# A change to a kernel

A Trainium2 kernel in raw Bass. Each change is traced through the code before it is run; then its result is given, and at the end why.

## The inputs

The reference program's inputs, by name, type and shape:

~~~text
x: float32 [16, 128, 256]
ctx_1024: float32 [16, 128, 256]
L0_attn_Wq: float32 [256, 1024]
L0_attn_Wk: float32 [256, 1024]
L0_attn_Wv: float32 [256, 1024]
L0_attn_Wg: float32 [256, 1024]
L0_attn_Wo: float32 [1024, 256]
L0_xattn_W: float32 [256, 256]
L0_ffn_gate_w: float32 [8, 256]
L0_ffn_down_w: float32 [8, 64, 256]
L0_ffn_down_b: float32 [8, 64]
L0_ffn_up_w: float32 [8, 256, 64]
L0_ffn_up_b: float32 [8, 256]
~~~

## The kernel

This version passes the check below. Parts that the changes do not touch are left out, as marked.

~~~python
from contextlib import ExitStack
import numpy as np
import concourse.bass as bass
from concourse import mybir
P = 128
F32 = mybir.dt.float32
F32R = mybir.dt.float32r
U32 = mybir.dt.uint32
ALU = mybir.AluOpType
ACT = mybir.ActivationFunctionType
AX = mybir.AxisListType.X
LN_EPS = 1e-5
# ... lines 13 to 15 left out
BLOCK = 32
OUTER = LEVELS - 1
# ... lines 18 to 20 left out
def shape_constants(sequences):
# ... lines 22 to 27 left out
    lanes = np.stack([np.arange(P) % (P // 2), np.arange(P)], axis=1).astype(np.float32)
    return ident, owned, lanes
def decoder_kernel(nc, x, ctx, ctxT, wq, wk, wv, wg, wo, xwT, gateT, expert, up_b,
                   ident_c, owned_c, lanes_c, out):
    B, T, D = x.shape
    H = wq.shape[1] // P
    KC = D // P
    GB = 4
    NG = B // GB
    N = GB * T
    U = NG * H
    E = gateT.shape[1]
    BN = expert.shape[0] // E
    TOP_K = 2
    assert T == P and D == 256 and N == 512 and E == 8 and TOP_K * BN == P and H == 8
    with ExitStack() as stack:
        def sb(name, shape, dt=F32):
            return stack.enter_context(nc.sbuf_tensor(name, shape, dt))
        def bank(name):
            return stack.enter_context(nc.psum_tensor(name, [P, 512], F32))
        def sem(name):
            return stack.enter_context(nc.semaphore(name))
# ... lines 50 to 52 left out
        wo_sb = sb("wo_sb", [P, H, D])
        xw_sb = sb("xw_sb", [P, KC, D])
        gate_sb = sb("gate_sb", [P, KC, E])
        upb_sb = sb("upb_sb", [P, D])
        ident = sb("ident", [P, P])
        N_IN = GB * BLOCK
        owned = sb("owned", [P, INNER, N_IN])
# ... lines 60 to 66 stand in the diff
        ctxT_sb = sb("ctxT_sb", [P, KC, GB, T])
        stats = sb("stats", [P, GB, 6])
        mean_var = sb("mean_var", [P, GB, 2])
        var_eps = sb("var_eps", [P, GB])
        rstd = sb("rstd", [P, GB])
        xn = sb("xn", [P, GB, D])
# ... lines 73 to 76 left out
        states = sb("states", [P, 2 * OUTER + 5, N])
# ... lines 78 to 85 left out
        x_mid = sb("x_mid", [P, GB, D])
# ... lines 87 to 90 left out
        hidden = probs
# ... lines 92 to 95 left out
        pooled = sb("pooled", [P, KC, GB])
        gated = sb("gated", [P, KC, GB, E])
        logits = sb("logits", [P, GB, E])
        gate_max = sb("gate_max", [P, GB])
        gate_exp = sb("gate_exp", [P, GB, E])
        gate_sum = sb("gate_sum", [P, GB])
        top_val = sb("top_val", [P, GB, 8])
        top_idx = sb("top_idx", [P, GB, 8], U32)
        row_idx = sb("row_idx", [P, GB], U32)
# ... lines 105 to 107 left out
        weight_e = sb("weight_e", [P, GB])
        weight_col = sb("weight_col", [P, GB])
        sel = sb("sel", [P, GB, 2 * D + 1])
# ... lines 111 to 118 left out
        AT_NEAR, AT_FAR, AT_NORM = 0, 2 * BLOCK, 6 * BLOCK
        HALF = BLOCK // 2
        ROW = 3 * HALF
        w_hi, w_split, xT_hi, xT_lo = sem("w_hi"), sem("w_split"), sem("xT_hi"), sem("xT_lo")
        wk_in, wg_in, wq_in, wv_in = (sem(n) for n in ("wk_in", "wg_in", "wq_in", "wv_in"))
        w_in, c_in, ctx_in, ctxT_in, out_free = (
            sem(n) for n in ("w_in", "c_in", "ctx_in", "ctxT_in", "out_free"))
        sel_in = (sem("sel_in0"), sem("sel_in1"))
        x_in = (sem("x_in0"), sem("x_in1"))
        ident_in, consts_set = sem("ident_in"), sem("consts_set")
        g_mm, q_mm, k_mm, v_mm, norm_mm, level_mm, o_mm, oT_mm, wo_mm, tail_mm = (
            sem(n) for n in ("g_mm", "q_mm", "k_mm", "v_mm", "norm_mm", "level_mm", "o_mm", "oT_mm", "wo_mm",
                             "tail_mm"))
        alpha_set, q_set, q_sq_set, k_set, k_sq_set, carry_set, near_out, attnT_set, oT_set = (
            sem(n) for n in ("alpha_set", "q_set", "q_sq_set", "k_set", "k_sq_set", "carry_set", "near_out",
                             "attnT_set", "oT_set"))
        decayed, span_set, kept, norm_sq_set, v_set, o_set = (
            sem(n) for n in ("decayed", "span_set", "kept", "norm_sq_set", "v_set", "o_set"))
        rk_set, rq_set, ln_stat, ln_var, ln_rstd, ln_out = (
            sem(n) for n in ("rk_set", "rq_set", "ln_stat", "ln_var", "ln_rstd", "ln_out"))
        x2T_set, probs_set, probsT_set, x3T_set, keys_set, downT_set, gelu_set, gate_exp_set = (
            sem(n) for n in ("x2T_set", "probs_set", "probsT_set", "x3T_set", "keys_set", "downT_set", "gelu_set",
                             "gate_exp_set"))
        mid_set, row_stat, max_set, rsum_set, cross_set, pooled_set, gated_set, logits_in, gate_max_set, logits_set = (
            sem(n) for n in ("mid_set", "row_stat", "max_set", "rsum_set", "cross_set", "pooled_set", "gated_set",
# ... lines 144 to 149 stand in the diff
            i, h = divmod(n, H)
            t = i - 1
            found = []
            if place == "S" and h == 3 and t >= 0:
                found = [("scores", t, 0)]
            if place == "S" and h == 4 and t >= 0:
# ... lines 156 to 158 left out
            if place == "S" and h == 0 and 2 <= i < NG:
                found = [("hid", i - 2, 0)]
# ... lines 161 to 164 left out
            if place == "B" and h == 3 and i + 1 < NG:
                found = [("xT", i + 1, 0), ("xT", i + 1, 1)]
            if place == "S" and h == 6 and t >= 0:
                found = [("gate", t, 0)]
            if place == "A" and h in (6, 7):
                found = [("keys", i, h - 6)]
            if place == "B" and h == 7 and 0 <= t < NG - 2:
                found = [("downT", t, 0), ("downT", t, 1)]
            if place == "B" and h == 0 and 2 <= i < NG:
                found = [("up", i - 2, 0), ("up", i - 2, 1)]
            return found
        def fill_order():
            order = [("xT", 0, 0), ("xT", 0, 1), ("k", 0), ("g", 0), ("q", 0), ("k", 1)]
            for n in range(U):
# ... lines 179 to 183 left out
                    order.append(("oT", n - 2))
                if n + 2 < U:
                    order.append(("k", n + 2))
                order.extend(tail_slot(n, "A"))
                if n >= 1:
                    order.append(("o", n - 1))
# ... lines 190 to 196 stand in the diff
        FILL = {name: j for j, name in enumerate(ORDER)}
        TAIL = {}
        for name in ORDER:
            if len(name) == 3:
                TAIL[name] = len(TAIL) + 1
        def freed_by(name):
            kind, n = name[0], name[1]
            if len(name) == 2:
# ... lines 205 to 210 stand in the diff
                    "hid": (gelu_set, n + 1), "up": (out_set, pair)}[kind]
        def ring_of(name):
            return ring[FILL[name] % 4]
        NORMS = [("x", 0)]
        for i in range(NG):
            NORMS.extend([("mid", i - 1)] if i > 0 else [])
            NORMS.extend([("x", i + 1)] if i + 1 < NG else [])
            NORMS.extend([("cross", i - 1)] if i > 0 else [])
        NORM_AT = {name: j for j, name in enumerate(NORMS)}
# ... lines 220 to 229 stand in the diff
            return half_bank[b // 2][0][:, D * (b % 2):D * (b % 2) + D]
        def positive(engine, s, value):
            if value > 0:
                engine.wait_ge(s, value)
        def view(tensor, start, dims):
            whole = tensor[:]
            return bass.AP(whole.tensor, whole.offset + start, [list(whole.ap[0])] + dims)
# ... lines 237 to 246 left out
        def halves(l, w, decays):
            q, k = tile_q(l), tile_k(l)
            first, second = (q + w, k) if decays else (q, k + w)
            return view(states, first, [[second - first, 2], [2 * w, N // (2 * w)], [1, w]])
# ... lines 251 to 259 left out
        def _(sp):
# ... lines 261 to 275 left out
            for dst, src, s in ((stage_k, wk, wk_in), (stage_g, wg, wg_in), (stage_q, wq, wq_in),
                                (stage_v, wv, wv_in)):
                sp.dma_start(dst.rearrange("p (c n) -> p c n", c=KC),
                             src.rearrange("(c p) n -> p c n", p=P)).then_inc(s, 16)
            for dst, src in ((owned, owned_c), (lanes, lanes_c)):
                sp.dma_start(dst[:], src).then_inc(c_in, 16)
            sp.dma_start(wo_sb[:], wo.rearrange("(h p) n -> p h n", p=P)).then_inc(w_in, 16)
            load_x(1)
            for dst, src in ((xw_sb, xwT), (gate_sb, gateT)):
                sp.dma_start(dst[:], src.rearrange("(c p) n -> p c n", p=P)).then_inc(w_in, 16)
# ... lines 286 to 288 left out
            for i in range(1, NG):
                sp.wait_ge(tail_mm, TAIL["keys", i - 1, 1])
# ... lines 291 to 297 left out
                sp.wait_ge(tail_mm, TAIL["cross", i - 1, 1])
# ... lines 299 to 302 left out
            for m in range(2):
                sp.wait_ge(out_set, 2 * NG + m)
                sp.dma_start(out[B - 2 + m], last_rows[:, 2 + m]).then_inc(out_free, 16)
            sp.wait_ge(out_free, 16 * (2 * NG + 1))
        @block.gpsimd
        def _(pool):
# ... lines 309 to 313 left out
            def ln_power(name):
                at = NORM_AT[name]
                pool.wait_ge(ln_var, at + 1)
                nc.gpsimd.tensor_tensor(rstd[:], var_eps[:], neg_half[:, 0:GB], ALU.pow).then_inc(ln_rstd, 1)
            def reciprocal_norms(m):
# ... lines 319 to 321 left out
                if m + 2 < U:
                    nc.gpsimd.tensor_tensor(rnorm[:, m % 4, GB:2 * GB], norm_sq[:, GB:2 * GB],
                                            neg_half[:, GB:2 * GB], ALU.pow).then_inc(rk_set, 1)
# ... lines 325 to 327 left out
            def fetch_experts(t, sequences, k=0):
                pool.wait_ge(idx_set, t + 1 + k)
                if t < NG - 1:
                    positive(pool, out_set, 2 * t)
                else:
                    pool.wait_ge(tail_mm, TAIL["up", t - 1, k])
                for b in sequences:
                    nc.gpsimd.indirect_dma_start(
                        sel[:, b], None, expert,
                        bass.IndirectOffsetOnAxis(ap=row_idx[:, b:b + 1], axis=0)).then_inc(sel_in[b // 2], 16)
# ... lines 338 to 359 left out
            for z, step in ((0, 1), (1, 1), (0, 2), (1, 2)):
                pool.wait_ge(half_row[z], AT_VAR if step == 1 else AT_VAR2)
# ... lines 362 to 366 left out
        def _(act):
            def alpha_out(n):
                act.wait_ge(g_mm, n + 1)
                positive(act, decayed, OUTER * (n - 1) + 2 if n > 0 else 0)
                nc.scalar.activation(alpha[:], ring_of(("g", n))[:], ACT.Sigmoid).then_inc(alpha_set, 1)
            def q_out(n):
# ... lines 373 to 375 left out
                src = ring_of(("q", n))
                nc.scalar.copy(view(states, raw_q(n), ODD_LAST), view(src, 0, NATURAL)).then_inc(q_set, 1)
                positive(act, norm_mm, n + 1 if n > 0 else 0)
                nc.scalar.activation(squares[:, 0], src[:], ACT.Square).then_inc(q_sq_set, 1)
            def k_out(n):
# ... lines 381 to 384 left out
                src = ring_of(("k", n))
                nc.scalar.copy(states[:, RAW_K + n % 3], src[:]).then_inc(k_set, 1)
                positive(act, norm_mm, n)
                nc.scalar.activation(squares[:, 1], src[:], ACT.Square).then_inc(k_sq_set, 1)
            def carry_odd_k(n):
# ... lines 390 to 394 left out
                nc.scalar.copy(view(states, tile_k(1) + 1, [[2, N // 2]]),
                               view(states, raw_k(n) + 1, [[2, N // 2]])).then_inc(carry_set, 1)
# ... lines 397 to 423 left out
            def oT_out(n):
                act.wait_ge(oT_mm, n + 1)
                nc.scalar.copy(oT_sb[:, n % 2], ring_of(("oT", n))[:]).then_inc(oT_set, 1)
            def tail_to(dst, name, s):
                act.wait_ge(tail_mm, TAIL[name])
                nc.scalar.copy(dst, ring_of(name)[:]).then_inc(s, 1)
# ... lines 430 to 432 left out
            def probs_out(t):
                act.wait_ge(max_set, t + 1)
                src = ring_of(("scores", t, 0))
                for b in range(GB):
                    last = nc.scalar.activation(probs[:, b], src[:, T * b:T * b + T], ACT.Exp,
                                                bias=neg_max[:, b:b + 1], accum_out=prob_sum[:, b:b + 1])
                last.then_inc(probs_set, 1)
            def gate_exp_out(t, of=slice(0, GB), k=0):
                act.wait_ge(logits_set, t + 1 + k)
                nc.scalar.activation(gate_exp[:, of], logits[:, of], ACT.Exp).then_inc(gate_exp_set, 1)
            def downT_out(t, z):
                tail_to(downT[:, 2 * z:2 * z + 2].rearrange("p b c n -> p (b c n)"), ("downT", t, z), downT_set)
            def gelu(t):
# ... lines 446 to 452 stand in the diff
                i, h = divmod(n, H)
                t = i - 1
                at = (h, place)
                if at == (0, "early") and i >= 2:
                    gelu(i - 2)
                if t >= 0:
# ... lines 459 to 468 left out
                    if at == (6, "mid"):
                        gate_exp_out(t)
                if at == (3, "end") and i + 1 < NG:
# ... lines 472 to 474 left out
                if at == (7, "end") and 0 <= t < NG - 2:
# ... lines 476 to 516 left out
                    for l in range(3, INNER):
                        carry(n + 1, l)
                tail_part(n, "end")
            t = NG - 1
            expand_blocks(U - 1)
            oT_out(U - 2)
            expand_wide(U - 1)
# ... lines 524 to 530 stand in the diff
                               half_bank[z][1][:].rearrange("p (c n) -> p c n", c=KC)).then_inc(half_out[z], 1)
            def half_probs(z):
                act.wait_ge(half_row[z], AT_NEG_MAX)
                for m in range(2):
                    b = 2 * z + m
                    last = nc.scalar.activation(probs[:, b], half_bank[z][0][:, T * m:T * m + T], ACT.Exp,
                                                bias=neg_max[:, b:b + 1], accum_out=prob_sum[:, b:b + 1])
                last.then_inc(half_out[z], 1)
            def half_probsT(z):
                act.wait_ge(half_mm[z], MM_PT)
                nc.scalar.copy(probsT[:, 2 * z:2 * z + 2],
                               half_bank[z][1][:, 0:2 * T].rearrange("p (b t) -> p b t", b=2)).then_inc(half_out[z], 1)
            def half_gelu(z):
                act.wait_ge(half_mm[z], MM_HID)
                for m in range(2):
# ... lines 546 to 564 stand in the diff
            downT_out(t, 1)
            half_gelu(1)
        @block.vector
        def _(dve):
            def wait_first(s, value):
                dve.wait_ge(s, value)
                nc.vector.memset(scratch[:], 0.0)
            def ln_variance(name, src):
                at = NORM_AT[name]
                for b in range(GB):
                    last = nc.vector.bn_stats(stats[:, b], src[:, b])
# ... lines 576 to 582 left out
                nc.vector.tensor_scalar(var_eps[:], mean_var[:, :, 1], LN_EPS, None, ALU.add).then_inc(ln_var, 1)
            def ln_normalize(name, src, read):
                dve.wait_ge(ln_rstd, NORM_AT[name] + 1)
                if read is not None:
                    dve.wait_ge(tail_mm, TAIL[read])
                for b in range(GB):
                    last = nc.vector.tensor_scalar(xn[:, b], src[:, b], mean_var[:, b, 0:1], rstd[:, b:b + 1],
                                                   ALU.subtract, ALU.mult)
                last.then_inc(ln_out, 1)
            def decay(n, l):
# ... lines 593 to 597 left out
                if l < OUTER:
# ... lines 599 to 601 left out
                    nc.vector.tensor_tensor(halves(l, w, True), halves(l - 1, w, True), by, ALU.mult).then_inc(decayed, 1)
                else:
                    for operand, at, span in ((0, T - BLOCK, 2), (1, 0, 1)):
                        src, dst = (view(states, tile_q(m) + operand * N + at, [[T, GB], [1, BLOCK]])
# ... lines 606 to 617 left out
            def span_products(n):
                m = N // 2
                odd = view(alpha, 1, [[2, m]])
                nc.vector.tensor_tensor(odd, view(alpha, 0, [[2, m]]), odd, ALU.mult).then_inc(span_set, 1)
                for l in range(2, INNER + 1):
                    m = N // 2 ** l
                    src, at, step = (alpha, 1, 2) if l == 2 else (spans, span_at(l - 1), 1)
                    dve.wait_ge(span_set, INNER * n + l - 1)
                    nc.vector.tensor_tensor(spans[:, span_at(l):span_at(l) + m], view(src, at, [[2 * step, m]]),
                                            view(src, at + step, [[2 * step, m]]), ALU.mult).then_inc(span_set, 1)
            def q_decayed(n):
                dve.wait_ge(q_set, n + 1)
                dve.wait_ge(span_set, INNER * n + 1)
                nc.vector.tensor_tensor(view(states, tile_q(1), NATURAL), view(states, raw_q(n), ODD_LAST),
                                        view(alpha, 0, NATURAL), ALU.mult).then_inc(decayed, 1)
            def keep(n, k):
# ... lines 634 to 645 left out
                to = 2 ** k if k > 0 else 0
                nc.vector.copy_predicated(view(blocks, to, natural), view(owned, k * N_IN + to, natural).bitcast(U32),
                                          view(lo_bank, at, order)).then_inc(kept, 1)
# ... lines 649 to 659 left out
            def v_scaled(n):
                pair, half = n // 2, n % 2
                dve.wait_ge(v_mm, n + 1)
                dve.wait_ge(rk_set, 2 * pair + 2)
                positive(dve, o_mm, 2 * pair - 2)
                by = view(rnorm, (2 * pair - 2) % 4 * 8 + 4 + 2 * half, [[1, 2], [8, 2], [0, P]])
                nc.vector.tensor_tensor(v_sb[:, pair % 2, 2 * half:2 * half + 2],
                                        ring_of(("v", n))[:].rearrange("p (b h v) -> p b h v", b=2, h=2), by,
                                        ALU.mult).then_inc(v_set, 1)
            def o_scaled(n):
# ... lines 670 to 672 left out
                nc.vector.tensor_tensor(o_sb[:], ring_of(("o", n))[:].rearrange("p (b v) -> p b v", b=GB),
                                        rnorm[:, (n - 1) % 4, 0:GB].unsqueeze(2).broadcast_to([P, GB, P]),
                                        ALU.mult).then_inc(o_set, 1)
            def residual(t):
                positive(dve, out_free, 16 * 2 * t)
                dve.wait_ge(x_in[t % 2], 16 * (t // 2 + 1))
                for z in range(2):
                    dve.wait_ge(wo_mm, 2 * t + z + 1)
                    nc.vector.tensor_tensor(x_mid[:, 2 * z:2 * z + 2], accs[z][:].rearrange("p (b d) -> p b d", b=2),
                                            x_buf[:, t % 2, 2 * z:2 * z + 2], ALU.add).then_inc(mid_set, 1)
                dve.wait_ge(mid_set, 2 * t + 2)
            def scores_max(t):
                dve.wait_ge(tail_mm, TAIL["scores", t, 0])
                nc.vector.tensor_reduce(row_max[:], ring_of(("scores", t, 0))[:].rearrange("p (b t) -> p b t", b=GB),
                                        AX, ALU.max).then_inc(row_stat, 1)
                dve.wait_ge(row_stat, t + 1)
                nc.vector.tensor_scalar(neg_max[:], row_max[:], -1.0, None, ALU.mult).then_inc(max_set, 1)
            def probs_rsum(t):
                dve.wait_ge(probs_set, t + 1)
                nc.vector.reciprocal(prob_rsum[:], prob_sum[:]).then_inc(rsum_set, 1)
            def cross_residual(t):
                dve.wait_ge(rsum_set, t + 1)
                for z in range(2):
                    dve.wait_ge(tail_mm, TAIL["cross", t, z])
                    src = ring_of(("cross", t, z))
                    for m in range(2):
                        b = 2 * z + m
                        ins = nc.vector.scalar_tensor_tensor(
                            out=x_mid[:, b], in0=src[:, D * m:D * m + D], scalar=prob_rsum[:, b:b + 1],
                            in1=x_mid[:, b], op0=ALU.mult, op1=ALU.add)
                    ins.then_inc(cross_set, 1)
            def xT_lower(i):
                for c in range(KC):
                    dve.wait_ge(xT_hi, KC * i + c + 1)
                    nc.vector.tensor_tensor(xnT[:, i % 2, LO, c], ring_of(("xT", i, c))[:],
                                            xnT[:, i % 2, HI, c].bitcast(F32), ALU.subtract).then_inc(xT_lo, 1)
            def pool_rows(t):
                dve.wait_ge(x3T_set, KC * (t + 1))
                nc.vector.tensor_reduce(pooled[:], rowsT[:].rearrange("p c (b t) -> p c b t", b=GB), AX,
                                        ALU.add).then_inc(pooled_set, 1)
            def gate_products(t, of=slice(0, GB)):
                count = of.stop - of.start
                positive(dve, logits_in, t)
                nc.vector.tensor_tensor(gated[:, :, of], pooled[:, :, of].unsqueeze(3).broadcast_to([P, KC, count, E]),
                                        gate_sb[:].unsqueeze(2).broadcast_to([P, KC, count, E]),
                                        ALU.mult).then_inc(gated_set, 1)
            def gate_logits(t, of=slice(0, GB), k=0):
                count = of.stop - of.start
                dve.wait_ge(tail_mm, TAIL["gate", t, k])
                nc.vector.tensor_scalar(logits[:, of].rearrange("p b e -> p (b e)"),
                                        ring_of(("gate", t, k))[:, 0:count * E], 1.0 / T, None,
                                        ALU.mult).then_inc(logits_in, 1)
                dve.wait_ge(logits_in, t + 1 + k)
                nc.vector.tensor_reduce(gate_max[:, of], logits[:, of], AX, ALU.max).then_inc(gate_max_set, 1)
                dve.wait_ge(gate_max_set, t + 1 + k)
                nc.vector.tensor_tensor(logits[:, of], logits[:, of],
                                        gate_max[:, of].unsqueeze(2).broadcast_to([P, count, E]),
                                        ALU.subtract).then_inc(logits_set, 1)
            steps = [0]
            def link(ins, plain=False):
                ins.then_inc(small, 1)
                steps[0] += 1
                (wait_first if plain else dve.wait_ge)(small, steps[0])
            def choose(t, of=slice(0, GB), k=0):
                count = of.stop - of.start
                dve.wait_ge(gate_exp_set, t + 1 + k)
                link(nc.vector.tensor_reduce(gate_sum[:, of], gate_exp[:, of], AX, ALU.add))
                link(nc.vector.reciprocal(gate_sum[:, of], gate_sum[:, of]))
                link(nc.vector.tensor_tensor(gate_exp[:, of], gate_exp[:, of],
                                             gate_sum[:, of].unsqueeze(2).broadcast_to([P, count, E]), ALU.mult), True)
                for b in range(of.start, of.stop):
                    ins = nc.vector.max(top_val[:, b], gate_exp[:, b])
                link(ins, True)
                for b in range(of.start, of.stop):
                    ins = nc.vector.max_index(top_idx[:, b], top_val[:, b], gate_exp[:, b])
                link(ins)
                for z in range(2):
                    positive(dve, sel_in[z], 16 * 2 * t)
                for j in range(TOP_K):
                    of_k = slice(BN * j, BN * j + BN)
                    ins = nc.vector.tensor_scalar(row_idx[of_k, of], top_idx[of_k, of, j], float(BN), lanes[of_k, 0:1],
                                                  ALU.mult, ALU.add)
                ins.then_inc(idx_set, 1)
            def choice_weights(t, of=slice(0, GB)):
# ... lines 757 to 763 left out
                for j in range(TOP_K):
                    of_k = slice(BN * j, BN * j + BN)
                    nc.vector.tensor_copy(weight_col[of_k, of], top_w[of_k, of, j])
                link(nc.vector.tensor_tensor(weight_k[:, of], weight_k[:, of], top_w[:, of], ALU.mult))
                nc.vector.tensor_tensor(weight_e[:, of], weight_k[:, of, 0], weight_k[:, of, 1],
                                        ALU.add).then_inc(weight_e_set, 1)
            def weigh_up(t, of=slice(0, GB)):
                for z in range(2):
                    if of.start <= 2 * z < of.stop:
                        dve.wait_ge(sel_in[z], 16 * 2 * (t + 1))
                dve.wait_ge(weight_e_set, t + 1)
                up = sel[:, of, D:2 * D]
                nc.vector.tensor_tensor(up, up, weight_col[:, of].unsqueeze(2).broadcast_to([P, of.stop - of.start, D]),
                                        ALU.mult).then_inc(up_set, 1)
            def last_residual(t, of=(0, 1)):
                for z in of:
                    dve.wait_ge(tail_mm, TAIL["up", t, z])
                    two = slice(2 * z, 2 * z + 2)
                    nc.vector.tensor_tensor(x_mid[:, two], ring_of(("up", t, z))[:].rearrange("p (b d) -> p b d", b=2),
                                            x_mid[:, two], ALU.add).then_inc(out_set, 1)
# ... lines 784 to 827 left out
            def split_weights(k):
# ... lines 829 to 831 left out
                nc.vector.tensor_tensor(parts[:, LO].rearrange("p c n -> p (c n)"), whole, upper,
                                        ALU.subtract).then_inc(w_split, 1)
# ... lines 834 to 880 left out
            def done(ins, z):
                ins.then_inc(half_row[z], 1)
            def half_sum(z, step):
# ... lines 884 to 888 left out
                else:
                    dve.wait_ge(half_row[z], AT_RSUM)
                    for m in range(2):
                        b = 2 * z + m
                        ins = nc.vector.scalar_tensor_tensor(
                            out=last_rows[:, b], in0=half_bank[z][0][:, D * m:D * m + D], scalar=prob_rsum[:, b:b + 1],
                            in1=last_rows[:, b], op0=ALU.mult, op1=ALU.add)
                    done(ins, z)
            def half_variance(z, step):
                two = slice(2 * z, 2 * z + 2)
                dve.wait_ge(half_row[z], step)
                for b in (2 * z, 2 * z + 1):
                    ins = nc.vector.bn_stats(stats[:, b], last_rows[:, b])
                done(ins, z)
                dve.wait_ge(half_row[z], step + 1)
                for b in (2 * z, 2 * z + 1):
                    ins = nc.vector.bn_aggr(mean_var[:, b], stats[:, b])
                done(ins, z)
                dve.wait_ge(half_row[z], step + 2)
                done(nc.vector.tensor_scalar(var_eps[:, two], mean_var[:, two, 1], LN_EPS, None, ALU.add), z)
            def half_xn(z, count):
                dve.wait_ge(half_rstd[z], count)
                for b in (2 * z, 2 * z + 1):
                    ins = nc.vector.tensor_scalar(xn[:, b], last_rows[:, b], mean_var[:, b, 0:1], rstd[:, b:b + 1],
                                                  ALU.subtract, ALU.mult)
                done(ins, z)
            def half_max(z):
                two = slice(2 * z, 2 * z + 2)
                dve.wait_ge(half_mm[z], MM_SCORES)
                scores = half_bank[z][0][:, 0:2 * T].rearrange("p (b t) -> p b t", b=2)
                done(nc.vector.tensor_reduce(row_max[:, two], scores, AX, ALU.max), z)
                dve.wait_ge(half_row[z], AT_MAX)
                done(nc.vector.tensor_scalar(neg_max[:, two], row_max[:, two], -1.0, None, ALU.mult), z)
            def half_rsum(z):
# ... lines 923 to 932 stand in the diff
                nc.vector.tensor_tensor(last_rows[:, two], half_bank[0][0][:].rearrange("p (b d) -> p b d", b=2),
                                        last_rows[:, two], ALU.add).then_inc(out_set, 1)
                for m in range(2):
                    dve.wait_ge(half_mm[1], MM_UP + m)
                    nc.vector.tensor_tensor(last_rows[:, 2 + m], up_home(2 + m), last_rows[:, 2 + m],
                                            ALU.add).then_inc(out_set, 1)
            t = NG - 1
            pair = (slice(0, 2), slice(2, 4))
# ... lines 941 to 946 left out
            half_max(0)
            half_max(1)
            half_rsum(0)
            half_sum(0, AT_SUM2)
            half_variance(0, AT_SUM2)
            half_rsum(1)
# ... lines 953 to 973 stand in the diff
        def _(pe):
            mm = nc.tensor.matmul
            PARTS = ((HI, HI), (HI, LO), (LO, HI))
            filled = [0]
            def fill(name):
                j = filled[0]
                assert ORDER[j] == name
                filled[0] += 1
                if j >= 4:
                    s, value = freed_by(ORDER[j - 4])
                    pe.wait_ge(s, value)
                return ring[j % 4]
            def project(w, name):
                n = name[1]
                i, h = divmod(n, H)
                dst = fill(name)
                if h == 0:
                    pe.wait_ge(xT_lo, KC * (i + 1))
                for c in range(KC):
                    for k, (a, b) in enumerate(PARTS):
                        last = mm(dst[:], w[:, a, c, P * h:P * h + P], xnT[:, i % 2, b, c],
                                  start=(c == 0 and k == 0), stop=(c == KC - 1 and k == 2))
                return last
            def project_v(n):
                i, h = divmod(n, H)
                pair, half = h // 2, h % 2
                dst = fill(("v", n))
# ... lines 1001 to 1008 left out
            def block_products(left, right, queries, at, row, columns):
                for b in range(GB):
                    for r in range(T // BLOCK):
                        start = T * b + BLOCK * r
                        to = at + b * row
# ... lines 1014 to 1056 left out
            def norms(m):
# ... lines 1058 to 1062 left out
                for a in range(2):
                    if (a == 0 and m < -1) or (a == 1 and m + 2 >= U):
                        continue
                    for b in range(GB):
                        for r in range(T // BLOCK):
                            at, to = T * b + BLOCK * r, AT_NORM + GB * a + b
# ... lines 1069 to 1071 left out
            def attend(n):
                dst = fill(("o", n))
# ... lines 1074 to 1080 left out
            def attend_transposed(n):
                dst = fill(("oT", n))
# ... lines 1083 to 1086 left out
            def output_projection(n):
# ... lines 1088 to 1093 left out
                for b in range(GB):
# ... lines 1095 to 1097 left out
                    if h == H - 1 and m == 1:
                        last.then_inc(wo_mm if i < NG - 1 else half_mm[z], 1)
            def transposed(name):
                dst = fill(name)
# ... lines 1102 to 1105 left out
            def scores(t):
                dst = fill(("scores", t, 0))
# ... lines 1108 to 1114 left out
            def probs_transposed(t):
                dst = fill(("probsT", t, 0))
# ... lines 1117 to 1120 left out
            def cross(t, z):
                dst = fill(("cross", t, z))
# ... lines 1123 to 1128 left out
            def gate(t, of=slice(0, GB), k=0):
                dst = fill(("gate", t, k))
                pe.wait_ge(gated_set, t + 1 + k)
                count = of.stop - of.start
                for c in range(KC):
                    last = mm(dst[:, 0:count * E], ones[:].broadcast_to([P, P]),
                              gated[:, c, of].rearrange("p b e -> p (b e)"), start=(c == 0), stop=(c == KC - 1))
                return last
            def cross_keys(i, j):
                dst = fill(("keys", i, j))
                pe.wait_ge(ctxT_in, 16 * KC * (i + 1))
                for c in range(KC):
                    last = mm(dst[:], xw_sb[:, c, P * j:P * j + P], ctxT_sb[:, c].rearrange("p b t -> p (b t)"),
                              start=(c == 0), stop=(c == KC - 1))
                return last
            def down_transposed(t, z):
                dst = fill(("downT", t, z))
                pe.wait_ge(sel_in[z], 16 * 2 * (t + 1))
                for m in range(2):
                    for c in range(KC):
                        to = (KC * m + c) * P
                        last = nc.tensor.transpose(dst[:, to:to + P], sel[:, 2 * z + m, P * c:P * c + P], ident[:])
                return last
            def hidden_units(t):
                dst = fill(("hid", t, 0))
                pe.wait_ge(downT_set, 2 * (t + 1))
                for b in range(GB):
                    for c in range(KC):
                        last = mm(dst[:, T * b:T * b + T], downT[:, b, c], rowsT[:, c, T * b:T * b + T],
                                  start=(c == 0), stop=(c == KC - 1))
                return last
            def up_projection(t, z):
                dst = fill(("up", t, z))
                pe.wait_ge(gelu_set, t + 1)
                pe.wait_ge(up_set, t + 1)
                for m in range(2):
# ... lines 1165 to 1171 stand in the diff
                    kind, t, k = name
                    if kind in ("x2T", "xT", "x3T"):
                        pe.wait_ge(ln_out, NORM_AT[{"x2T": "mid", "xT": "x", "x3T": "cross"}[kind], t] + 1)
                        last = transposed(name)
                    elif kind == "scores":
                        last = scores(t)
                    elif kind == "probsT":
                        last = probs_transposed(t)
                    elif kind == "cross":
                        last = cross(t, k)
                    elif kind == "gate":
                        last = gate(t)
                    elif kind == "keys":
                        last = cross_keys(t, k)
                    elif kind == "downT":
                        last = down_transposed(t, k)
                    elif kind == "hid":
                        last = hidden_units(t)
                    else:
                        last = up_projection(t, k)
                    last.then_inc(tail_mm, 1)
# ... lines 1193 to 1195 left out
            for c in range(KC):
                transposed(("xT", 0, c)).then_inc(tail_mm, 1)
# ... lines 1198 to 1234 left out
            for z in range(2):
                down_transposed(t - 1, z).then_inc(tail_mm, 1)
            attend_transposed(U - 1)
            output_projection(U - 1)
            def half_transposed(z, step):
                pe.wait_ge(half_row[z], AT_XN if step == MM_X2T else AT_XN2)
                for c in range(KC):
                    for m in range(2):
                        to = 2 * T * c + T * m
                        last = nc.tensor.transpose(half_bank[z][1][:, to:to + T], xn[:, 2 * z + m, P * c:P * c + P],
                                                   ident[:])
                last.then_inc(half_mm[z], 1)
            def half_scores(z):
                pe.wait_ge(half_out[z], TO_X2T)
                for m in range(2):
                    b = 2 * z + m
                    for c in range(KC):
                        last = mm(half_bank[z][0][:, T * m:T * m + T], lastT[:, c, T * b:T * b + T], projT[:, c, b],
                                  start=(c == 0), stop=(c == KC - 1))
                last.then_inc(half_mm[z], 1)
            def half_probsT(z):
                pe.wait_ge(half_out[z], TO_PROBS)
                for m in range(2):
                    last = nc.tensor.transpose(half_bank[z][1][:, T * m:T * m + T], probs[:, 2 * z + m], ident[:])
                last.then_inc(half_mm[z], 1)
            def half_context(z):
                pe.wait_ge(half_out[z], TO_PT)
                for m in range(2):
# ... lines 1263 to 1270 stand in the diff
            half_scores(1)
            half_probsT(0)
# ... lines 1273 to 1285 stand in the diff
                for m in range(2):
                    b = 2 * z + m
                    if b == GB - 1:
                        pe.wait_ge(out_set, 2 * t)
                    mm(up_home(b), weight_e[:, b:b + 1].broadcast_to([P, P]), upb_sb[:],
                       start=(m == 0 or b == GB - 1), stop=False)
            def half_hidden(z):
                pe.wait_ge(downT_set, 2 * t + 1 + z)
                pe.wait_ge(half_out[z], TO_X3T)
                for m in range(2):
                    b = 2 * z + m
                    for c in range(KC):
                        last = mm(half_bank[z][1][:, T * m:T * m + T], downT[:, b, c], lastT[:, c, T * b:T * b + T],
                                  start=(c == 0), stop=(c == KC - 1))
                last.then_inc(half_mm[z], 1)
            def half_up(z):
                pe.wait_ge(up_set, t + 1 + z)
                for m in range(2):
                    b = 2 * z + m
                    pe.wait_ge(half_out[z], TO_GELU + m)
                    mm(up_home(b), hidden[:, b], sel[:, b, D:2 * D],
                       start=False, stop=(m == 1 or z == 1)).then_inc(half_mm[z], 1)
            down_transposed(t, 0).then_inc(tail_mm, 1)
# ... lines 1309 to 1311 left out
            down_transposed(t, 1).then_inc(tail_mm, 1)
# ... lines 1313 to 1315 left out
def kernel(x, ctx_1024, L0_attn_Wq, L0_attn_Wk, L0_attn_Wv, L0_attn_Wg, L0_attn_Wo, L0_xattn_W,
# ... lines 1317 to 1319 left out
    E, BN, D = L0_ffn_down_w.shape
    ident, owned, lanes = shape_constants(4)
# ... lines 1322 to 1342 left out
~~~

## The check

Each version is built for the chip and then run in the instruction-level simulator with its race detector on. The run must end, and the outputs must be finite and agree with the reference within bounds. A version can fail by a data race, a semaphore race, a deadlock, NaN or inf, wrong values, a read of memory that it has not written, or a refusal by the build. The simulator fills memory that was never written with NaN and refuses most reads of bytes that still belong to an earlier tile.

## Change 1, to the kernel above

~~~diff
--- before.py
+++ after.py
@@ -60,7 +60,7 @@
         lanes = sb("lanes", [P, 2])
         ones = sb("ones", [P, 1])
         scratch = sb("scratch", [P, 1])
-        warm = sb("warm", [P, 5])
+        warm = sb("warm", [P, 6])
         neg_half = sb("neg_half", [P, 8])
         x_buf = sb("x_buf", [P, 2, GB, D])
         ctx_sb = sb("ctx_sb", [P, GB, D])
@@ -144,6 +144,7 @@
                              "logits_in", "gate_max_set", "logits_set"))
         small, idx_set, weight_e_set, up_set, out_set = (
             sem(n) for n in ("small", "idx_set", "weight_e_set", "up_set", "out_set"))
+        pool_mm = sem("pool_mm")
         half_mm, half_out, half_row, half_rstd = (
             (sem(n + "0"), sem(n + "1")) for n in ("half_mm", "half_out", "half_row", "half_rstd"))
         def tail_slot(n, place):
@@ -190,7 +191,7 @@
                 order.extend(tail_slot(n, "B"))
             t = NG - 1
             order.extend([("oT", U - 2), ("o", U - 1), ("downT", t - 1, 0), ("downT", t - 1, 1), ("oT", U - 1),
-                          ("hid", t - 1, 0), ("up", t - 1, 0), ("gate", t, 0), ("up", t - 1, 1), ("gate", t, 1),
+                          ("hid", t - 1, 0), ("up", t - 1, 0), ("gate", t, 0), ("gate", t, 1), ("up", t - 1, 1),
                           ("downT", t, 0), ("downT", t, 1)])
             return order
         ORDER = fill_order()
@@ -205,6 +206,8 @@
                 return {"g": (alpha_set, n + 1), "q": (q_sq_set, n + 1), "k": (k_sq_set, n + 1), "v": (v_set, n + 1),
                         "o": (o_set, n + 1), "oT": (oT_set, n + 1)}[kind]
             pair = 2 * n + name[2] + 1
+            if kind == "gate" and n == NG - 1:
+                return idx_set, n + 1 + name[2]
             return {"xT": (xT_lo, pair), "x2T": (x2T_set, pair), "scores": (probs_set, n + 1),
                     "probsT": (probsT_set, n + 1), "cross": (cross_set, pair), "x3T": (x3T_set, pair),
                     "gate": (logits_in, n + 1 + name[2]), "keys": (keys_set, pair), "downT": (downT_set, pair),
@@ -220,10 +223,11 @@
         (MM_WO, MM_X2T, MM_SCORES, MM_PT, MM_AV, MM_X3T, MM_HID, MM_UP) = range(1, 9)
         (TO_X2T, TO_PROBS, TO_PT, TO_X3T, TO_GELU) = range(1, 6)
         (AT_MID, AT_STATS, AT_MEAN, AT_VAR, AT_XN, AT_MAX, AT_NEG_MAX, AT_RSUM,
-         AT_SUM2, AT_STATS2, AT_MEAN2, AT_VAR2, AT_XN2, AT_POOLED) = range(1, 15)
+         AT_SUM2, AT_STATS2, AT_MEAN2, AT_VAR2, AT_XN2) = range(1, 14)
         half_bank = ((acc0, lo_bank), (acc1, hi_bank))
         last_rows = x_buf[:, (NG - 1) % 2]
         lastT = states[:, 0:KC]
+        hidden_third = states[:, KC].rearrange("p (b t) -> p b t", b=GB)
         def up_home(b):
             if b == GB - 1:
                 return ring_of(("up", NG - 2, 1))[:, 0:D]
@@ -446,7 +450,7 @@
                 act.wait_ge(tail_mm, TAIL["hid", t, 0])
                 src = ring_of(("hid", t, 0))
                 for b in range(GB):
-                    last = nc.scalar.activation(hidden[:, b], src[:, T * b:T * b + T], ACT.Gelu,
+                    last = nc.scalar.activation((hidden_third if t == NG - 2 else hidden)[:, b], src[:, T * b:T * b + T], ACT.Gelu,
                                                 bias=sel[:, b, 2 * D:2 * D + 1])
                 last.then_inc(gelu_set, 1)
             def tail_part(n, place):
@@ -524,7 +528,6 @@
             downT_out(t - 1, 0)
             oT_out(U - 1)
             downT_out(t - 1, 1)
-            nc.scalar.activation(warm[:, 1:2], neg_half[:, 0:1], ACT.Exp)
             def half_rows(z, step):
                 act.wait_ge(half_mm[z], MM_X2T if step == TO_X2T else MM_X3T)
                 nc.scalar.copy(lastT[:, :, 2 * T * z:2 * T * z + 2 * T],
@@ -546,19 +549,19 @@
                     b = 2 * z + m
                     nc.scalar.activation(hidden[:, b], half_bank[z][1][:, T * m:T * m + T], ACT.Gelu,
                                          bias=sel[:, b, 2 * D:2 * D + 1]).then_inc(half_out[z], 1)
+            nc.scalar.activation(warm[:, 5:6], neg_half[:, 0:1], ACT.Gelu)
+            gelu(t - 1)
             half_rows(0, TO_X2T)
+            nc.scalar.activation(warm[:, 1:2], neg_half[:, 0:1], ACT.Exp)
             half_rows(1, TO_X2T)
             half_probs(0)
             half_probsT(0)
             half_probs(1)
             half_probsT(1)
-            nc.scalar.activation(warm[:, 2:3], neg_half[:, 0:1], ACT.Gelu)
-            gelu(t - 1)
             half_rows(0, TO_X3T)
-            nc.scalar.activation(warm[:, 3:4], neg_half[:, 0:1], ACT.Exp)
             half_rows(1, TO_X3T)
-            for z in range(2):
-                gate_exp_out(t, slice(2 * z, 2 * z + 2), z)
+            act.wait_ge(logits_set, t + 1)
+            nc.scalar.activation(gate_exp[:], logits[:], ACT.Exp, scale=1.0 / T).then_inc(gate_exp_set, 1)
             nc.scalar.activation(warm[:, 4:5], neg_half[:, 0:1], ACT.Gelu)
             downT_out(t, 0)
             half_gelu(0)
@@ -923,10 +926,38 @@
                 two = slice(2 * z, 2 * z + 2)
                 dve.wait_ge(half_out[z], TO_PROBS)
                 done(nc.vector.reciprocal(prob_rsum[:, two], prob_sum[:, two]), z)
-            def half_pooled(z):
-                dve.wait_ge(half_out[z], TO_X3T)
-                src = lastT[:, :, 2 * T * z:2 * T * z + 2 * T].rearrange("p c (b t) -> p c b t", b=2)
-                done(nc.vector.tensor_reduce(pooled[:, :, 2 * z:2 * z + 2], src, AX, ALU.add), z)
+            def half_gated(z):
+                of = pair[z]
+                dve.wait_ge(pool_mm, z + 1)
+                nc.vector.tensor_tensor(gated[:, :, of],
+                                        view(ring_of(("gate", t, z)), 0, [[2, KC], [1, 2], [0, E]]),
+                                        gate_sb[:].unsqueeze(2).broadcast_to([P, KC, 2, E]),
+                                        ALU.mult).then_inc(gated_set, 1)
+            def half_choose(z):
+                dve.wait_ge(tail_mm, TAIL["gate", t, z])
+                sums = ring_of(("gate", t, z))
+                for m in range(2):
+                    ins = nc.vector.max(top_val[:, 2 * z + m], sums[:, E * (m + 1):E * (m + 2)])
+                link(ins, True)
+                for m in range(2):
+                    ins = nc.vector.max_index(top_idx[:, 2 * z + m], top_val[:, 2 * z + m],
+                                              sums[:, E * (m + 1):E * (m + 2)])
+                link(ins)
+                dve.wait_ge(sel_in[z], 16 * 2 * t)
+                for j in range(TOP_K):
+                    of_k = slice(BN * j, BN * j + BN)
+                    ins = nc.vector.tensor_scalar(row_idx[of_k, pair[z]], top_idx[of_k, pair[z], j], float(BN),
+                                                  lanes[of_k, 0:1], ALU.mult, ALU.add)
+                ins.then_inc(idx_set, 1)
+            def choice_probs():
+                nc.vector.tensor_tensor(logits[:], top_val[:], top_val[:, :, 0:1].broadcast_to([P, GB, E]),
+                                        ALU.subtract).then_inc(logits_set, 1)
+                last_residual(t - 1, (0,))
+                dve.wait_ge(gate_exp_set, t + 1)
+                link(nc.vector.tensor_reduce(gate_sum[:], gate_exp[:], AX, ALU.add))
+                link(nc.vector.reciprocal(gate_sum[:], gate_sum[:]))
+                link(nc.vector.tensor_tensor(top_val[:], gate_exp[:],
+                                             gate_sum[:].unsqueeze(2).broadcast_to([P, GB, E]), ALU.mult))
             def half_last():
                 dve.wait_ge(half_mm[0], MM_UP + 1)
                 two = slice(0, 2)
@@ -953,21 +984,15 @@
             half_sum(1, AT_SUM2)
             half_xn(0, 2)
             half_variance(1, AT_SUM2)
+            half_gated(0)
             half_xn(1, 2)
-            half_pooled(0)
-            dve.wait_ge(half_row[0], AT_POOLED)
-            gate_products(t, pair[0])
-            last_residual(t - 1, (0,))
-            half_pooled(1)
-            gate_logits(t, pair[0], 0)
-            dve.wait_ge(half_row[1], AT_POOLED)
-            gate_products(t, pair[1])
-            choose(t, pair[0], 0)
-            gate_logits(t, pair[1], 1)
-            choose(t, pair[1], 1)
+            half_choose(0)
+            half_gated(1)
+            half_choose(1)
+            choice_probs()
+            last_residual(t - 1, (1,))
             choice_weights(t)
             weigh_up(t, pair[0])
-            last_residual(t - 1, (1,))
             weigh_up(t, pair[1])
             half_last()
         @block.tensor
@@ -1165,7 +1190,7 @@
                     b = 2 * z + m
                     to = dst[:, D * m:D * m + D]
                     mm(to, weight_e[:, b:b + 1].broadcast_to([P, P]), upb_sb[:], start=True, stop=False)
-                    last = mm(to, hidden[:, b], sel[:, b, D:2 * D], start=False, stop=True)
+                    last = mm(to, (hidden_third if t == NG - 2 else hidden)[:, b], sel[:, b, D:2 * D], start=False, stop=True)
                 return last
             def tail_part(n, place):
                 for name in tail_slot(n, place):
@@ -1263,8 +1288,25 @@
                     b = 2 * z + m
                     last = mm(half_bank[z][0][:, D * m:D * m + D], probsT[:, b], ctx_sb[:, b], start=True, stop=True)
                 last.then_inc(half_mm[z], 1)
+            def half_pooled(z):
+                dst = fill(("gate", t, z))
+                pe.wait_ge(half_row[z], AT_XN2)
+                for c in range(KC):
+                    for m in range(2):
+                        last = mm(dst[:, 2 * c + m:2 * c + m + 1], xn[:, 2 * z + m, P * c:P * c + P], ones[:],
+                                  start=(c == 0 and m == 0), stop=(c == KC - 1 and m == 1))
+                last.then_inc(pool_mm, 1)
+            def half_gate(z):
+                dst = ring_of(("gate", t, z))
+                pe.wait_ge(gated_set, t + 1 + z)
+                for c in range(KC):
+                    last = mm(dst[:, E:3 * E], ones[:].broadcast_to([P, P]),
+                              gated[:, c, 2 * z:2 * z + 2].rearrange("p b e -> p (b e)"),
+                              start=(c == 0), stop=(c == KC - 1))
+                return last
             pe.wait_ge(ctx_in, 16 * NG)
             pe.wait_ge(keys_set, KC * NG)
+            hidden_units(t - 1).then_inc(tail_mm, 1)
             half_transposed(0, MM_X2T)
             half_scores(0)
             half_transposed(1, MM_X2T)
@@ -1273,13 +1315,12 @@
             half_context(0)
             half_probsT(1)
             half_context(1)
-            hidden_units(t - 1).then_inc(tail_mm, 1)
-            half_transposed(0, MM_X3T)
             up_projection(t - 1, 0).then_inc(tail_mm, 1)
-            half_transposed(1, MM_X3T)
-            gate(t, slice(0, 2), 0).then_inc(tail_mm, 1)
+            for z in range(2):
+                half_pooled(z)
+                half_transposed(z, MM_X3T)
+                half_gate(z).then_inc(tail_mm, 1)
             up_projection(t - 1, 1).then_inc(tail_mm, 1)
-            gate(t, slice(2, 4), 1).then_inc(tail_mm, 1)
             def half_bias(z):
                 pe.wait_ge(weight_e_set, t + 1)
                 pe.wait_ge(half_row[z], AT_SUM2)
~~~

### Trace

1. The hunks in order.
   - `warm` grows to 6 columns.
   - Semaphore `pool_mm` is added.
   - `ORDER` swaps ("up", t-1, 1) with ("gate", t, 1).
   - `freed_by` for the last gate becomes `idx_set`.
   - `AT_POOLED` goes, and `hidden_third = states[:, KC]` arrives.
   - `gelu` and `up_projection` use `hidden_third` when t == NG-2.
   - ScalarE's tail is reordered: `gelu(t - 1)` moves first, and one exp with scale 1/T covers all four sequences.
   - VectorE loses `half_pooled` and `gate_logits` in the tail. It gains `half_gated`, `half_choose` and `choice_probs`.
   - TensorE gains `half_pooled` and `half_gate`, and `hidden_units(t - 1)` moves ahead of the first half transpose.

2. Ring slots. Numbering the tail list from 0: oT(U-2) 0, o(U-1) 1, downT(t-1) 2 and 3, oT(U-1) 4, hid 5, up0 6, gate0 7, gate1 8, up1 9, downT(t) 10 and 11. TensorE fills hid, up0, gate0, gate1, up1, downT, so `assert ORDER[j] == name` holds. Fill waits: hid on `o_set` U, up0 and gate0 on `downT_set` 2t-1 and 2t, gate1 on `oT_set`, up1 on `gelu_set` t, downT0 on `out_set` 2t-1, downT1 on `idx_set` t+1. Every value has a producer. `up_home(3)` follows up1 to relative slot 1, while the downT fills take slots 2 and 3. The line `pe.wait_ge(out_set, 2 * t)` covers the residual read there. No overlap.

3. `tail_mm` counts. `TAIL` follows `ORDER`: hid, up0, gate0, gate1, up1, downT. The increments follow the same order, since `half_gate(z).then_inc(tail_mm, 1)` comes for z = 0, 1 before up1. `half_pooled` increments only `pool_mm`, to 1 and then 2. Counts agree.

4. Can the pooling matmuls destroy each other's columns? c=0,m=0 starts at column 0; columns 1, 2 and 3 follow without start. The Trainium skill's PSUM page says the first flagged matmul clears the bits of the whole bank in its quadrants, and unflagged ones overwrite where the bit is clear. Each column is written once, hence correct. Shapes: xn slice [128,128] against `ones[:]` [128,1] gives [128,1], the token sum per feature. This is what reducing the transposed rows gave.

5. Gate matmul into the same bank, columns 8 to 23. `start=(c == 0)` clears bits but not data, and the pooled columns are already consumed because `pe.wait_ge(gated_set, t + 1 + z)` precedes it. Previous `gate_products` gave t increments, so t+1 and t+2 match. VectorE's access of the bank therefore ends before TensorE writes there, which rules out a collision. `half_choose` reads 8:16 and 16:24 after `TAIL["gate", t, z]`. The view `[[2, KC], [1, 2], [0, E]]` reads column 2c+m, in the order of the writes. Only one operand lies in PSUM and the output is SBUF fp32.

6. Does writing `gated` lack the old `logits_in` wait? VectorE already executed `gate_logits(t-1)`, which waited for the gate matmul's `tail_mm`; so the earlier reader is finished. The two halves use disjoint slices.

7. `half_choose`. `max` on 8 raw sums, then `link(ins, True)`, then `max_index`, then link, then `row_idx` after `sel_in[z]` at 32t. `idx_set` reaches t+1 and t+2, as `fetch_experts` needs. Order of sums equals order of softmax. The bank is released only by `idx_set`, after both reads.

8. `choice_probs`. The subtraction writes `logits` [P,4,8]. The prior reader was ScalarE's exp for t-1, observed through `gate_exp_set` t. `logits_set` stood at t, so t+1 fits. exp((s - s_max)/T) over all eight sorted sums equals the softmax numerator, and its sum is the full denominator because E == 8. `top_val` is rewritten only after `gate_exp_set`, which implies the subtraction finished. The links protect the reductions. `top_w` and the first lines of `choice_weights` are left out; `top_val` again holds sorted probabilities, as before.

9. `hidden_third`. Is states row 2 still live when `gelu(t - 1)` writes it? ScalarE waits for TAIL hid; that matmul follows `output_projection(U - 1)`, and the skill's TensorE page says matmuls complete in program order. TensorE's reads of states are done, and the VectorE decays feeding them precede through `decayed`. `lastT` uses rows 0 and 1 only. After this, the printed lines read row 2 only in `up_projection(t - 1, ...)`. The separate home is needed, as `half_probs` writes `probs` before up0 reads its hidden rows. `half_gelu` still uses `probs`, with `half_mm` MM_HID after all probability transposes.

10. Deadlock walk. ScalarE `gelu(t - 1)` needs hid, whose `downT_set` 2t comes from `downT_out(t - 1, 1)` issued earlier. TensorE then does the first-half work and up0, needing `gelu_set` t and `up_set` t. VectorE: `half_xn(0, 2)`, then `half_variance(1)`, then `half_gated(0)` waits `pool_mm` 1. TensorE supplies it from AT_XN2 = 13 for z=0 alone. VectorE then issues `half_xn(1, 2)`. TensorE's gate0 needs `gated_set` t+1, already given; `half_choose(0)` proceeds; pool 1 needs XN2 of z=1, also given. Next `choice_probs` waits up0, already issued, and ScalarE's exp, which needs both X3T copies and `logits_set` t+1 from the subtraction that `choice_probs` issues first. No circle.

11. Removed waits. VectorE no longer waits for `half_out` TO_X3T, but it no longer reads `lastT`. Half counters: 13 increments up to XN2, and nothing printed waits for 14. The pooling matmul and the transpose both wait AT_XN2 before reading `xn`, and no later writer of `xn` appears. `fetch_experts` for k=1 waits TAIL up1, so experts are not overwritten early. `last_residual` still yields `out_set` 2t-1 then 2t. `warm[:, 5:6]` is in bounds.

12. The riskiest new access is `hidden_third` over states row 2, closed by `act.wait_ge(tail_mm, TAIL["hid", t, 0])`. Next is the shared gate bank, closed by `gated_set`. Some residual doubt lies in left-out lines such as `choice_weights` and the aliases near `states`. The forecast is a pass.

Verdict before the run: it passes the check (chance of passing: 82 in 100).

### Result

The version passed the check. It also gave the right result on a Trainium2 chip.

## Why change 1 passed

A near version failed with a data race:

~~~text
RaceCondition: Single-core race (core 0)
WRITE(weight_e) without proper synchronization with prior op READ(weight_e) which is PE instruction #5703, but this WRITE is only synchronized with PE instructions through #5702.
Prior Instruction I-11769 :  PE Matmult wait:S[up_set]>=3 out=[dt.float32@ring3_set:[[512, 128], [1, 256]]] in=[dt.float32@upb_sb_set:[[256, 128], [1, 256]], dt.float32@weight_e_set+2:[[4, 128], [0, 128]]] start_tensor_calc=True stop_tensor_calc=False tile_size=(128, 128) tile_position=(0, 0) 
[cut]
~~~

From that version to this one:

~~~diff
--- before.py
+++ after.py
@@ -228,4 +228,5 @@
         last_rows = x_buf[:, (NG - 1) % 2]
         lastT = states[:, 0:KC]
+        hidden_third = states[:, KC].rearrange("p (b t) -> p b t", b=GB)
         def up_home(b):
             if b == GB - 1:
@@ -450,5 +451,5 @@
                 src = ring_of(("hid", t, 0))
                 for b in range(GB):
-                    last = nc.scalar.activation(hidden[:, b], src[:, T * b:T * b + T], ACT.Gelu,
+                    last = nc.scalar.activation((hidden_third if t == NG - 2 else hidden)[:, b], src[:, T * b:T * b + T], ACT.Gelu,
                                                 bias=sel[:, b, 2 * D:2 * D + 1])
                 last.then_inc(gelu_set, 1)
@@ -990,7 +991,7 @@
             half_choose(1)
             choice_probs()
+            last_residual(t - 1, (1,))
             choice_weights(t)
             weigh_up(t, pair[0])
-            last_residual(t - 1, (1,))
             weigh_up(t, pair[1])
             half_last()
@@ -1190,5 +1191,5 @@
                     to = dst[:, D * m:D * m + D]
                     mm(to, weight_e[:, b:b + 1].broadcast_to([P, P]), upb_sb[:], start=True, stop=False)
-                    last = mm(to, hidden[:, b], sel[:, b, D:2 * D], start=False, stop=True)
+                    last = mm(to, (hidden_third if t == NG - 2 else hidden)[:, b], sel[:, b, D:2 * D], start=False, stop=True)
                 return last
             def tail_part(n, place):
~~~

The change could most easily break `weight_e`. `up_projection(t - 1, 1)` reads it as a stationary operand, and `choice_weights(t)` on VectorE rewrites it. In the kernel before the change, TensorE issued up1 ahead of the second gate product. `gate_logits(t, pair[1], 1)` waits on `TAIL["gate", t, 1]`, so that wait also proved up1's reads done. The change issues gate1 before up1, and `half_choose(1)`'s wait on the same name no longer covers up1.

Now `last_residual(t - 1, (1,))` stands before `choice_weights(t)`. Its `dve.wait_ge(tail_mm, TAIL["up", t, z])`, called with t - 1 and z = 1, restores the order. The Trainium skill's TensorE page says matmuls complete in program order, so the increment on the last matmul covers both `weight_e` reads. `last_residual(t - 1, (0,))` in `choice_probs` covers up0.

The near version called `last_residual(t - 1, (1,))` only after `choice_weights(t)` and the first `weigh_up`. Its message names a PE matmul with `up_set` at 3, `weight_e_set+2` and `upb_sb_set`. That is the first matmul of up1, b = 2. The write was synchronized only through #5702, one short of #5703; #5702 is likely gate1's last matmul. The deciding rule, that a rewrite must wait for the other engine's last reader, comes from the message.

The trace in hindsight. The forecast was right. The fact that decides the near pair, that up1 precedes `choice_weights`, appears in no step, not even in the deadlock walk of step 10. No step asks who last read `weight_e` before its rewrite, or notes that the gate/up swap removed the old cover. Step 12 ranks `hidden_third` and the gate bank highest and omits this pair. Steps 8, 9 and 12 rest partly on left-out lines, for `choice_weights` and for uses of `states`; the result settles those doubts for this run, on simulator and chip.

To carry over. When two products swap places on TensorE, list every wait on the one now issued earlier, and check which reads of the one now issued later it used to cover, including small operands such as `weight_e` that another engine rewrites.
